# A change to a kernel

A Trainium2 kernel in raw Bass. Each change is traced through the code before it is run; then its result is given, and at the end why.

## The inputs

From the reference program:

~~~python
kernel_name = 'mk_prb_d1_jaxref_r8_5d4ddb'
_drawn_inputs = setup_inputs
def setup_inputs(seed: int=0):
    np.random.seed(seed)
    _w = jnp.asarray
    def _L0_attn_setup():
        import jax, jax.numpy as jnp
        import numpy as np
        B, S, D = (2, 256, 128)
        H, DH = (16, 64)
        SCALE = DH ** (-0.5)
        key = jax.random.key(seed)
        ks = jax.random.split(key, 5)
        def w(k, shape):
            return jax.random.normal(k, shape, dtype=jnp.float32) * 0.02
        return {'x': jax.random.normal(ks[0], (B, S, D), dtype=jnp.float32), 'Wq': w(ks[1], (D, H * DH)), 'Wk': w(ks[2], (D, H * DH)), 'Wv': w(ks[3], (D, H * DH)), 'Wo': w(ks[4], (H * DH, D)), 'bo': jnp.zeros((D,), dtype=jnp.float32)}
    _L0_attn_in = _L0_attn_setup()
    def _L0_ffn_setup():
        import jax, jax.numpy as jnp
        import numpy as np
        B, T, D, E = (4, 128, 128, 8)
        HD = 4 * D
        key = jax.random.key(seed)
        k1, k2, k3, k4 = jax.random.split(key, 4)
        std = 0.5 * D ** (-0.5)
        bound = 3.0 ** 0.5 * std
        x = jax.random.normal(k1, (B, T, D), dtype=jnp.float32)
        router_w = jax.random.normal(k2, (E, D), dtype=jnp.float32) * 0.02
        expert_fc = jax.random.uniform(k3, (E, D, HD), dtype=jnp.float32, minval=-bound, maxval=bound)
        expert_proj = jax.random.normal(k4, (E, D, HD), dtype=jnp.float32) * 0.02
        return {'x': x, 'router_w': router_w, 'expert_fc': expert_fc, 'expert_proj': expert_proj}
    _L0_ffn_in = _L0_ffn_setup()
    _d = {'L0_attn_x': _L0_attn_in['x'], 'L0_attn_Wq': _L0_attn_in['Wq'], 'L0_attn_Wk': _L0_attn_in['Wk'], 'L0_attn_Wv': _L0_attn_in['Wv'], 'L0_attn_Wo': _L0_attn_in['Wo'], 'L0_attn_bo': _L0_attn_in['bo'], 'L0_ffn_router_w': _L0_ffn_in['router_w'], 'L0_ffn_expert_fc': _L0_ffn_in['expert_fc'], 'L0_ffn_expert_proj': _L0_ffn_in['expert_proj']}
    _x0 = _d['L0_attn_x']
    _d['L0_attn_x'] = jax.random.normal(jax.random.fold_in(jax.random.key(seed), 1), (1, 2048, 128), dtype=_x0.dtype)
    del _x0
    return _d
def setup_inputs(seed=0):
    import zlib
    import numpy as np
    out = dict(_drawn_inputs(seed))
    spreads = {'L0_attn_bo': (0.0, 0.316)}
    factors = {'L0_attn_Wq': 8.0, 'L0_attn_Wk': 8.0, 'L0_attn_Wv': 8.0, 'L0_attn_Wo': 8.0}
    for name, (base, spread) in spreads.items():
        noise = np.random.default_rng([zlib.crc32(name.encode()), seed]).standard_normal(out[name].shape)
        drawn = base * np.exp(spread * noise) if base else spread * noise
        out[name] = jnp.asarray(drawn.astype(out[name].dtype))
    for name, factor in factors.items():
        out[name] = (out[name] * factor).astype(out[name].dtype)
    return out
~~~

## The kernel

This version passes the check below. Parts that the changes do not touch are left out, as marked.

~~~python
from contextlib import ExitStack
import numpy as np
import concourse.bass as bass
from concourse import mybir
F32 = mybir.dt.float32
F32R = mybir.dt.float32r
U32 = mybir.dt.uint32
I32 = mybir.dt.int32
ALU = mybir.AluOpType
ACT = mybir.ActivationFunctionType
AX = mybir.AxisListType
S, D, H, DH = 2048, 128, 16, 64
E, HD = 8, 512
P = 128
NT = S // P
QB = 512
JB = S // QB
TB = QB // P
PAIRS = H // 2
NB = PAIRS * JB
# ... lines 21 to 23 left out
class Lin:
    def __init__(self, off, coef=0, i=None):
        self.off, self.coef, self.i = off, (coef if i is not None else 0), i
    def __add__(self, k):
        return Lin(self.off + k, self.coef, self.i)
    def __sub__(self, k):
        return self + (-k)
    def __floordiv__(self, k):
        assert self.coef % k == 0
        return Lin(self.off // k, self.coef // k, self.i)
    def __mod__(self, k):
        assert self.coef % k == 0
        return self.off % k
    def place(self, a, r=0):
        v = a * self.off + r
        return v if self.i is None else self.i * (a * self.coef) + v
    def times(self, a, r=0):
        assert self.i is None or a * self.off + r >= 1
        return self.place(a, r)
def wait(eng, sem, value):
    if isinstance(value, int) and value <= 0:
        return
    eng.wait_ge(sem, value)
def address(eng, value):
    return value if isinstance(value, int) else eng.snap(value)
SQ = 32
# ... lines 50 to 61 stand in the diff
assert FETCH[0][0] >= TILE0 + TILES and len(SORT) == len(FETCH) == NT
def layer(nc, x, wq, wk, wv, wo, bo, router_wT, fc, projT, out):
    with ExitStack() as ctx:
        def sb(name, shape, dt=F32):
            return ctx.enter_context(nc.sbuf_tensor(name, shape, dt))
        def sem(name):
            return ctx.enter_context(nc.semaphore(name))
        def bank(name, n=1):
            return ctx.enter_context(nc.psum_tensor(name, [P, n * QB], F32))
        Y = sb("Y", [P, NT, D])
        xT, xhi, xlo = sb("xT", [P, S]), sb("xhi", [P, S], F32R), sb("xlo", [P, S], F32R)
        ident, ones = sb("ident", [P, P]), sb("ones", [P, P])
        own = [slice(0, DH), slice(DH, P)]
        other = [slice(DH, P), slice(0, DH)]
# ... lines 76 to 87 left out
        xn_rows = nc.dram_tensor("xn_rows", (S, D), F32, kind="Internal").ap()
        back = K1[0][0][:, :].bitcast(F32).rearrange("p (t d) -> p t d", d=D)
# ... lines 90 to 107 left out
        sorted_x = nc.dram_tensor("sorted_x", (TILES * P, D), F32, kind="Internal").ap()
        sorted_y = nc.dram_tensor("sorted_y", (TILES * P, D), F32, kind="Internal").ap()
# ... lines 110 to 112 left out
        part, den, row = (spare[0:r, k * SQ:(k + 1) * SQ] for k, r in enumerate((P, SQ, SQ)))
        parts = sb("parts", [SQ, P])
        rows_rd = nc.dram_tensor("rows_rd", (2, QB), F32, kind="Internal").ap()
        on = osb
        mx = sb("mx", [P, 2, UNITS])
        nm, mrow = sb("nm", [P, SQ], F32R), sb("mrow", [SQ, P], F32R)
        MB_all, SB_all = bank("MB", 3), bank("SB", 3)
        MB, SB = ([a[:, k * QB:(k + 1) * QB] for k in range(3)] for a in (MB_all, SB_all))
        OB, XB = bank("OB"), bank("XB")
        t_s, t_m, t_pv, t_q, t_k, t_v, t_den, t_wo = (
            sem(f"t_{n}") for n in ("s", "m", "pv", "q", "k", "v", "den", "wo"))
        a_e, a_o, a_q, a_k, a_w, a_v = (
            [sem("a_e0"), sem("a_e1")], *(sem(f"a_{n}") for n in ("o", "q", "k", "w", "v")))
        v_m, v_nm, v_mrow, v_q, v_k, v_w, v_rd, v_y = (
            sem(f"v_{n}") for n in ("m", "nm", "mrow", "q", "k", "w", "rd", "y"))
        sums = [[sem(f"sum{h}_{k}") for k in range(2)] for h in range(2)]
        g_on, g_k0, a_k0 = sem("g_on"), sem("g_k0"), sem("a_k0")
        d_one = [sem(f"d_one{k}") for k in range(2)]
        d_x, d_c = [sem(f"d_x{j}") for j in range(JB)], sem("d_c")
        v_half, v_mv, a_std, v_rs, v_xn, t_x, a_x, g_lo, g_y, g_i, g_z = (sem(n_) for n_ in (
            "v_half", "v_mv", "a_std", "v_rs", "v_xn", "t_x", "a_x", "g_lo", "g_y", "g_i", "g_z"))
        t_lg, t_rk, v_r, v_mask, v_slot, v_own = (
            sem(n_) for n_ in ("t_lg", "t_rk", "v_r", "v_mask", "v_slot", "v_own"))
        d_sort = [sem(f"d_sort{k}") for k in range(2)]
        d_tile, d_tok, v_tok, t_up, t_down, a_up, a_res, g_hid, d_res, d_back, v_back = (
            sem(n_) for n_ in ("d_tile", "d_tok", "v_tok", "t_up", "t_down", "a_up", "a_res", "g_hid", "d_res",
                               "d_back", "v_back"))
        d_q, d_nm = ([sem(f"d_{n}{k}") for k in range(QS)] for n in ("q", "nm"))
        d_k, d_w, d_wo = ([sem(f"d_{n}{k}") for k in range(2)] for n in ("k", "w", "wo"))
        d_k0 = [sem(f"d_k0{c}") for c in range(JB)]
        d_q0 = sem("d_q0_")
# ... lines 144 to 155 stand in the diff
            return (n, i - 3) if i >= 3 else (n - 1, i - 3 + UNITS)
        def on_dve(n):
            if n.off == NB - 1:
                return {t: [t] for t in range(1, NT)}
            first = 11 if n.off == 0 else 9 if n.off in (1, 2, 3, NB - 4, NB - 3, NB - 2) else 10
            return {NT: list(range(first, NT))}
        def on_pool(n, kt):
            return all(kt not in tiles for tiles in on_dve(n).values())
        def batches(kt):
            return {4: [(0, 4)], 8: [(4, 4)], 12: [(8, 4)], NT - 1: [(12, 3)]}.get(kt, [])
        def added(n, kt):
# ... lines 167 to 173 stand in the diff
            return []
        def schedule(eng, first, block, last):
            first()
            block(Lin(0))
            for n in range(1, NB):
                block(Lin(n))
            last()
        def before(n, limit):
# ... lines 182 to 193 stand in the diff
            wait(eng, d_k[pair % 2], (pair // 2).times(JB * KD, JB * KD))
        def k_chunks(pair, c):
            return (pair // 2 * JB + c) * KD
        def staging_free(eng, kind, *job):
            if kind == "k":
                pair, c = job
                if c % 2:
                    wait(eng, d_k[pair.off % 2], k_chunks(pair.off, c))
                else:
                    q_ready(eng, Lin((pair.off - 1) * JB + 2 + c // 2))
            else:
                n = job[0] - 2
                if n.off % JB in (1, 2) and n.off < NB - JB:
                    pair = n.off // JB + 1
# ... lines 208 to 210 left out
        def chunk(a, j):
            return a[:, j * TB:(j + 1) * TB, :]
# ... lines 213 to 216 left out
        def has_tile(n):
            return TILE0 <= n.off < TILE0 + TILES
        with nc.Block() as block:
            @block.sync
            def _(sp):
                def load_w(pair):
                    k, cols = pair % 2, bass.ds(address(sp, pair.place(P)), P)
                    wait(sp, t_v, pair.times(JB, -JB))
                    for n, w in enumerate((wq, wk, wv)):
                        sp.dma_start(wraw[k][:, n, :], w[:, cols]).then_inc(d_w[k], 16)
                def load_wo(pair):
                    rows = bass.ds(address(sp, pair.place(P)), P)
                    if pair.i is not None or pair.off:
                        wait(sp, t_wo, pair.times(JB, 1 - JB))
                    sp.dma_start(wo_s[pair % 2][:, :], wo[rows, :]).then_inc(d_wo[pair % 2], 16)
                def copy(dst, src, s):
                    sp.dma_start(dst.bitcast(F32), src.bitcast(F32)).then_inc(s, 16)
# ... lines 234 to 239 stand in the diff
                        copy(Q1[k][h][other[h], :], low[own[h], :], d_q[k])
                def spread_k(pair, c):
                    k, q = pair % 2, slice(c * QB, (c + 1) * QB)
                    wait(sp, v_k, pair.times(JB, c + 1 - JB))
                    for h in range(2):
                        copy(K1[k][h][own[h], q], high[own[h], :], d_k[k])
                        copy(K1[k][h][other[h], q], high[own[h], :], d_k[k])
                        copy(K2[k][h][own[h], q], low[own[h], :], d_k[k])
                def spread_k0(c):
                    q = slice(c * QB, (c + 1) * QB)
                    sp.wait_ge(a_k0, c + 1)
                    for h in range(2):
                        copy(K1[0][h][other[h], q], K1[0][h][own[h], q], d_k0[c])
                def spread_q0():
# ... lines 254 to 282 left out
                def load_sort(half):
                    sp.wait_ge(d_xn, 16 * JB)
                    if half == 0:
                        sp.wait_ge(v_slot, 1)
                    else:
                        sp.wait_ge(d_sort[0], 16 * NT // 2)
                    for k in range(2):
                        j = 2 * half + k
                        sp.dma_start(to_sort[k], xn_rows[j * QB:(j + 1) * QB, :].rearrange("(t p) d -> p t d", p=P))\
                          .then_inc(d_xb, 16)
# ... lines 293 to 300 left out
                def first():
                    xv = x.rearrange("o (t p) d -> p (o t) d", p=P)
                    for j in range(JB):
                        sp.dma_start(chunk(Y, j), chunk(xv, j)).then_inc(d_x[j], 16)
                    load_w(Lin(0))
# ... lines 306 to 310 left out
                    for j in range(JB):
                        sp.wait_ge(v_xn, j + 1)
                        sp.dma_start(xn_rows[j * QB:(j + 1) * QB, :].rearrange("(t p) d -> p t d", p=P), xn[j]).then_inc(d_xn, 16)
# ... lines 314 to 317 left out
                    load_w(Lin(1))
                    load_wo(Lin(0))
# ... lines 320 to 322 left out
                    spread_q(Lin(1))
# ... lines 324 to 327 left out
                    place_max(Lin(0))
                    sp.wait_ge(g_z, 4 + 2 * QS)
                    place_ones(1)
                def one(n):
                    pair = n // JB
                    if n % JB == 1 and n.off < NB - 2 * JB:
# ... lines 334 to 338 left out
                    for job in kv_job(n, AT_K[0]):
# ... lines 340 to 344 left out
                    if n.off == TILE0 - 1:
# ... lines 346 to 348 left out
                    if has_tile(n + 1):
                        load_tokens(n + 1 - TILE0)
                    for job in kv_job(n, AT_K[1]):
# ... lines 352 to 354 left out
                        load_sort(1)
                    if n % JB == 1 and n.off < NB - JB:
                        load_wo(pair + 1)
                    if has_tile(n):
                        store_tile(n - TILE0)
                    if n.off == TILE0 - 1:
                        sp.wait_ge(v_own, 1)
                    if has_tile(n + 1):
                        load_tile(n + 1 - TILE0)
                    if n.off < NB - 1:
                        place_max(n + 1)
                    if n.off < NB - 2:
                        spread_q(n + 2)
                def last():
# ... lines 369 to 375 stand in the diff
                        sp.wait_ge(v_y, NB + q)
                        sp.dma_start(ov[:, k:k + 1, :], Y[:, k:k + 1, :]).then_inc(d_out, 16)
                    sp.wait_ge(d_out, 16 * (JB - 1 + TB))
                schedule(sp, first, one, last)
            @block.gpsimd
            def _(pool):
                def add(n, kt, h):
                    a, done = acc[h][n % 2], sums[h][n % 2]
                    wait(pool, a_e[h], n.times(NT, kt + 1))
                    if kt == 1:
                        src = EX[h][0]
                    else:
                        wait(pool, done, added(n, kt - 1))
                        src = a
                    pool.tensor_tensor(a[:, :], src[:, :], EX[h][kt][:, :], ALU.add).then_inc(done, 1)
# ... lines 391 to 408 left out
                def sort_tokens(ks):
                    pool.wait_ge(v_slot, 1)
                    pool.wait_ge(d_res, 16)
                    for k in ks:
                        pool.wait_ge(d_xb, 32 * (k // (2 * TB) + 1))
                        pool.indirect_dma_start(sorted_x, indexed(k), to_sort[k // TB % 2][:, k % TB, :], None).then_inc(d_sort[2 * k // NT], 16)
                def fetch_results(ks):
                    pool.wait_ge(d_res, 16 * (TILES + 1))
                    pool.wait_ge(t_s, 2 * NT * FETCH[0][0])
                    for k in ks:
                        pool.indirect_dma_start(back[:, k, :], None, sorted_y, indexed(k)).then_inc(d_back, 16)
                def first():
# ... lines 421 to 450 left out
                    low_x(1)
                    pool.wait_ge(g_lo, 2)
                    low_x(2)
                    low_x(3)
                    pool.wait_ge(g_lo, 4)
                    for c in range(JB):
                        low_k0(c)
                    pool.wait_ge(g_k0, 2 * JB)
                    for z in q_zeros[4:] + k_zeros[2:]:
                        zero(z)
                    pool.wait_ge(g_z, 4 + 2 * QS)
                    pool.wait_ge(d_c, 32)
                    for j in range(JB):
# ... lines 464 to 469 stand in the diff
                        if kt == AT_UP + 1 and has_tile(n):
                            square(n - TILE0)
                        if on_pool(n, kt):
                            add(n, kt, 0)
                        add(n, kt, 1)
                        if (n.off, kt) in SORT:
# ... lines 476 to 482 stand in the diff
                    for h in range(2):
                        wait(act, t_s, n.times(2 * NT, 2 * kt + h + 1))
                        if n.off:
                            wait(act, t_pv, (n - 1).times(NT, NT))
                            wait(act, sums[h][(n - 1) % 2], added(n - 1, kt))
                        elif kt < JB and h == 1:
                            act.wait_ge(d_xn, 16 * JB)
                        act.activation(EX[h][kt][:, :], SB[bank_of(n, 2 * kt + h)][:, :], ACT.Exp).then_inc(a_e[h], 1)
                def split_w(pair):
                    k = pair % 2
                    wait(act, d_w[k], (pair // 2).times(48, 48))
                    wait(act, t_q, pair.times(JB, -JB))
                    act.activation(whi[k][:, :, :], wraw[k][:, 0:2, :], ACT.Copy).then_inc(a_w, 1)
                def high_q(m):
                    wait(act, t_q, m.times(1, 1))
                    if m.off == 1:
                        act.wait_ge(d_q0, 64)
                    else:
                        staging_free(act, "q", m)
                    act.activation(high[:, :], XB[:, :], ACT.Copy, scale=SCALE).then_inc(a_q, 1)
                def kv(kind, pair, c):
                    if kind == "k":
                        wait(act, t_k, pair.times(JB, c + 1))
                        staging_free(act, "k", pair, c)
                        act.activation(high[:, :], XB[:, :], ACT.Copy).then_inc(a_k, 1)
                    else:
                        wait(act, t_v, pair.times(JB, c + 1))
                        wait(act, t_pv, pair.times(NT * JB))
                        act.activation(V[:, c * TB:(c + 1) * TB, :].rearrange("p t d -> p (t d)"), XB[:, :],
                                       ACT.Copy).then_inc(a_v, 1)
# ... lines 513 to 544 left out
                def first():
# ... lines 546 to 548 left out
                    split_w(Lin(0))
                    root(1)
                    turned(0)
                    turned(1)
                    root(2)
                    root(3)
                    high_q0()
                    high_k0(0)
                    high_k0(1)
                    for p in range(UNITS // 2):
                        kind, c = BETWEEN.get(p, (None, 0))
                        if kind == "t":
                            turned(c)
                            copy_k0(c - 2)
# ... lines 563 to 570 stand in the diff
                    for kt in range(NT):
                        exps(n, kt)
                        for job in kv_job(n, kt):
                            kv(*job)
                        if has_tile(n):
                            if kt == AT_UP:
                                rectify(n - TILE0)
                            if kt == AT_DOWN:
# ... lines 579 to 586 stand in the diff
            @block.vector
            def _(dve):
                def maxima(m, i, u=None):
                    u = i if u is None else u
                    wait(dve, t_m, m.times(UNITS, i + 1))
                    dve.tensor_reduce(mx[:, m % 2, u:u + 1], MB[bank_of(m, i)][:, :], AX.X, ALU.max).then_inc(v_m, 1)
                def maxima_pair(p):
                    u = p % TB * JB + p // TB
                    dve.wait_ge(t_m, 2 * p + 2)
                    dve.tensor_reduce(mx[:, 0, u:u + TB * JB + 1:TB * JB], PAIR[p % 2].rearrange("p (a k) -> p a k", a=2), AX.X,
                                      ALU.max).then_inc(v_m, 2)
                def minus_max(m):
                    wait(dve, v_m, m.times(UNITS, UNITS))
                    if m.off == 0:
# ... lines 601 to 603 left out
                def turn_max(m):
                    wait(dve, v_nm, m.times(1, 1))
                    if not (m.i is None and m.off == 0):
                        old = m - 1
                        wait(dve, d_nm[old % QS], (old // QS).times(MD, MD))
                    for j in range(P // SQ):
                        squares = slice(j * SQ, (j + 1) * SQ)
                        ins = dve.transpose(mrow[:, squares].bitcast(F32), nm[squares, :].bitcast(F32))
                    ins.then_inc(v_mrow, 1)
                def add(n, kt):
# ... lines 614 to 620 left out
                    dve.tensor_tensor(a[:, :], src[:, :], EX[0][kt][:, :], ALU.add).then_inc(sums[0][n % 2], 1)
                def add_own(n, kt):
                    for t in on_dve(n).get(kt, []):
                        add(n, t)
# ... lines 625 to 628 left out
                def statistics(j):
                    tiles = range(j * TB, (j + 1) * TB)
                    dve.wait_ge(d_x[j], 16)
                    for k in tiles:
                        ins = dve.bn_stats(halves[:, k, :], Y[:, k, :])
# ... lines 634 to 638 left out
                def rows(j):
# ... lines 640 to 643 left out
                    for k in range(j * TB, (j + 1) * TB):
                        ins = dve.tensor_scalar(xn[j][:, k - j * TB, :], Y[:, k, :], mean_var[:, k, 0:1], rstd[:, k:k + 1],
# ... lines 646 to 668 left out
                def rank(part):
                    if part == 0:
                        count_tokens()
                    elif part == 1:
                        first_tiles()
                    else:
                        find_slots()
                def count_tokens():
# ... lines 677 to 680 left out
                    step(dve.tensor_tensor_scan(cum[:, :, :].rearrange("p e t -> p (e t)"),
                                                gate[:, :, :].rearrange("p e t -> p (e t)"),
                                                total[:, :, :].rearrange("p e t -> p (e t)"), 0.0, ALU.mult, ALU.add))
                    dve.wait_ge(v_mask, 2)
                    step(dve.tensor_tensor(place[:, :, :], place[:, :, :], cum[:, :, :], ALU.add))
                    step(dve.tensor_tensor(place[:, :, :], place[:, :, :], total[:, :, :], ALU.subtract))
                def first_tiles():
                    step(dve.tensor_tensor(total[:, :, :], cum[:, :, NT - 1:NT].to_broadcast([P, E, NT]),
                                           under(tokens_in[:, :], E), ALU.is_gt))
                    step(dve.tensor_reduce(tiles_of[:, :], total[:, :, :], AX.X, ALU.add))
                    step(dve.tensor_tensor_scan(end[:, :], one_e[:, :], tiles_of[:, :], 0.0, ALU.mult, ALU.add))
                    step(dve.tensor_tensor(first_tile[:, :], end[:, :], tiles_of[:, :], ALU.subtract))
                    step(dve.scalar_tensor_tensor(out=place[:, :, :], in0=over(first_tile[:, :], NT), scalar=float(P),
                                                  in1=place[:, :, :], op0=ALU.mult, op1=ALU.add))
                def find_slots():
                    step(dve.tensor_tensor(place[:, :, :], place[:, :, :], mask[:, :, :], ALU.mult))
                    step(dve.tensor_reduce(top[:, :], place[:, :, :].rearrange("p e t -> p t e"), AX.X, ALU.add))
                    dve.tensor_copy(slot[:, :], top[:, :]).then_inc(v_slot, 1)
                def find_owners():
                    step(dve.tensor_tensor(past[:, :, :], over(tile_no[:, :], E), under(end[:, :], TILES), ALU.is_ge))
                    step(dve.tensor_reduce(owner[:, :], past[:, :, 0:E - 1], AX.X, ALU.add))
                    dve.tensor_reduce(owner_i[:, :], owner[:, :].unsqueeze(2), AX.X, ALU.max).then_inc(v_own, 1)
                def turn_tokens(r):
# ... lines 704 to 713 stand in the diff
                                             op0=ALU.mult, op1=ALU.subtract).then_inc(v_q, 1)
                def low_k(pair, c):
                    wait(dve, a_k, pair.times(JB, c + 1))
                    dve.tensor_tensor(low[:, :], XB[:, :], high[:, :], ALU.subtract).then_inc(v_k, 1)
                def fold_sums(n, h):
                    wait(dve, sums[h][n % 2], added(n, NT - 1))
                    if h == 0:
                        wait(dve, g_on, n.times(1))
                    else:
                        wait(dve, v_part, n.times(2, 1))
                    dve.transpose(turned[:, :], acc[h][n % 2][:, :]).then_inc(v_turn, 1)
                    wait(dve, v_turn, n.times(2, h + 1))
                    dve.tensor_reduce(part[:, h * QB // SQ:(h + 1) * QB // SQ], turned[:, :].rearrange("p (t k) -> p t k", k=SQ),
                                      AX.X, ALU.add).then_inc(v_part, 1)
                def sum_parts(n, step):
                    if step in (1, 2):
                        wait(dve, v_part, n.times(2, 2))
                        for j in (2 * step - 2, 2 * step - 1):
                            ins = dve.transpose(parts[:, j * SQ:(j + 1) * SQ], part[j * SQ:(j + 1) * SQ, :])
                        ins.then_inc(v_parts, 1)
                    if step == 3:
                        wait(dve, v_parts, n.times(2, 2))
                        dve.tensor_reduce(den[:, :], parts[:, :].rearrange("t (j b) -> t b j", j=P // SQ), AX.X, ALU.add)                           .then_inc(v_den, 1)
                    if step == 4:
                        wait(dve, v_den, n.times(1, 1))
                        wait(dve, d_row, n.times(16))
# ... lines 740 to 747 stand in the diff
                    statistics(0)
                    rows(0)
                    statistics(1)
                    low_w(Lin(0))
                    rows(1)
                    statistics(2)
                    statistics(3)
                    rows(2)
                    rows(3)
                    for p in range(UNITS // 2):
                        maxima_pair(p)
                        if p == 1:
                            low_q0()
                        kind, c = BETWEEN.get(p - 1, (None, 0))
# ... lines 762 to 773 stand in the diff
                        for h in range(2):
                            for m, u in units(n, kt, h):
                                maxima(m, u)
                        if 0 < n.off < NB - 1:
                            late = n.off - 1 in LATE
                            if late and kt == 1:
                                fold_sums(n - 1, 1)
                            sum_parts(n - 1, kt - late)
                        for kind, pair, c in kv_job(n, kt):
                            if kind == "k":
                                low_k(pair, c)
# ... lines 785 to 805 stand in the diff
                            find_owners()
                        if n.off not in LATE:
                            fold_sums(n, 1)
# ... lines 809 to 821 stand in the diff
                        dve.scalar_tensor_tensor(out=y, in0=LAST[q // 2][h][:, q * P:(q + 1) * P], scalar=rd[:, 2 * q + h:2 * q + h + 1],
                                                 in1=y, op0=ALU.mult, op1=ALU.add).then_inc((v_y0, v_y)[h], 1)
                    dve.wait_ge(t_den, 1)
                    dve.reciprocal(rd[:, 0:2 * TB], XB[:, 0:2 * TB]).then_inc(v_rd, 1)
                    dve.wait_ge(v_rd, 1)
                    sum_head(0, 0)
                    for q in range(TB):
                        if q + 1 < TB:
                            sum_head(q + 1, 0)
                        sum_head(q, 1)
                schedule(dve, first, one, last)
            @block.tensor
            def _(pe):
                freed = [(a_x, JB)]
# ... lines 836 to 854 left out
                def ranks():
                    take_spare(v_mask, 2)
                    pe.wait_ge(g_i, 6)
                    pe.wait_ge(v_mask, 1)
                    chosen = mask[:, :, :].rearrange("p e t -> p (e t)")
                    pe.matmul(XB[:, 0:NT * E], before_p[:, :], chosen, start=True, stop=True)
                    pe.matmul(XB[:, NT * E:2 * NT * E], ones[:, :], chosen, start=True, stop=True).then_inc(t_rk, 1)
# ... lines 862 to 874 left out
                def high_scores(n, kt, h):
# ... lines 876 to 879 left out
                    elif bank_of(n, 2 * kt + h) == 2:
# ... lines 881 to 884 left out
                def low_scores(n, kt, h):
# ... lines 886 to 889 left out
                    pe.matmul(SB[bank_of(n, 2 * kt + h)][:, :], K2[par][h][:, keys], Q2[k][h][:, :],
                              start=False, stop=True).then_inc(t_s, 1)
                def max_unit(m, i, u=None):
# ... lines 893 to 896 left out
                    if m.off > 1 or i >= 3:
                        wait(pe, v_m, m0.times(UNITS, i0 + 1))
                    elif i == 0:
                        pe.wait_ge(v_q, 1)
                    else:
                        pe.wait_ge(v_m, UNITS - 2)
# ... lines 903 to 907 left out
                def max_pair(p):
                    q, c = p % TB, p // TB
                    wait(pe, v_m, 2 * p - 2)
# ... lines 911 to 937 left out
                def make_q(m, bank=XB):
                    if bank is XB:
                        take_spare(v_q, m.times(1, 1))
                    wait(pe, v_w, (m // JB).times(1, 1))
                    split_product(0, (m // JB) % 2, m % JB, bank).then_inc(t_q, 1)
                def make_kv(kind, pair, c, bank=XB):
                    if kind == "k":
                        if bank is XB:
                            take_spare(v_k, pair.times(JB, c + 1 - JB))
                        wait(pe, v_w, pair.times(1, 1))
                        split_product(1, pair % 2, c, bank).then_inc(t_k, 1)
                    else:
                        take_spare(a_v, pair.times(JB, c + 1))
                        wait(pe, d_w[pair % 2], (pair // 2).times(48, 48))
                        for k in range(TB):
                            tok = slice((c * TB + k) * P, (c * TB + k + 1) * P)
                            mm = pe.matmul(XB[:, k * P:(k + 1) * P], xT[:, tok], wraw[pair % 2][:, 2, :],
                                           start=True, stop=True)
                        mm.then_inc(t_v, 1)
                def project(n):
                    take_spare(v_y, n.times(1, 1))
                    pair = n // JB
                    wait(pe, g_on, n.times(1, 1))
                    wait(pe, d_wo[pair % 2], (pair // 2).times(16, 16))
                    for q in range(TB):
                        mm = pe.matmul(XB[:, q * P:(q + 1) * P], on[:, q * P:(q + 1) * P], wo_s[pair % 2][:, :],
                                       start=True, stop=True)
                    mm.then_inc(t_wo, 1)
                def first():
                    pe.wait_ge(g_i, 4)
                    def first_k(c):
# ... lines 969 to 971 left out
                        make_kv("k", Lin(0), c, START[c])
# ... lines 973 to 976 left out
                        pe.matmul(START_Q[:, :], whi[0][:, 0, :], xhi[:, q], start=True, stop=False)
                        pe.matmul(START_Q[:, :], wlo[0][:, 0, :], xhi[:, q], start=False, stop=False)
                        turn_x(1)
                        pe.wait_ge(g_lo, 1)
                        pe.matmul(START_Q[:, :], whi[0][:, 0, :], xlo[:, q], start=False, stop=True).then_inc(t_q, 1)
                    turn_x(0)
                    first_q()
                    first_k(0)
                    first_k(1)
                    for p in range(UNITS // 2):
                        max_pair(p)
                        kind, c = BETWEEN.get(p, (None, 0))
                        if kind == "t":
# ... lines 990 to 997 stand in the diff
                            logits(c)
                    for u in range(MIDDLE):
# ... lines 1000 to 1005 stand in the diff
                        for h in range(2):
                            if not start or 2 * kt + h >= FIRST_S:
                                high_scores(n, kt, h)
# ... lines 1009 to 1016 stand in the diff
                            if kt == AT_DOWN:
# ... lines 1018 to 1031 stand in the diff
                    n = Lin(NB - 1)
                    take_spare(v_rd, 1)
                    for h in range(2):
                        wait(pe, sums[h][n % 2], added(n, NT - 1))
                    for q in range(TB):
                        for h in range(2):
                            mm = pe.matmul(XB[:, 2 * q + h:2 * q + h + 1], acc[h][n % 2][:, q * P:(q + 1) * P], ones[:, 0:1],
                                           start=True, stop=True)
                    mm.then_inc(t_den, 1)
                    pe.wait_ge(a_o, NB)
                    pe.wait_ge(v_m, UNITS * NB)
                    for q in range(TB):
                        for h in range(2):
                            mm = pe.matmul(LAST[q // 2][h][:, q * P:(q + 1) * P], osb[own[h], q * P:(q + 1) * P],
                                           wo_s[(PAIRS - 1) % 2][own[h], :], start=True, stop=True)
                        if q % 2:
                            mm.then_inc(t_wo, 1)
                schedule(pe, first, one, last)
def kernel(L0_attn_x, L0_attn_Wq, L0_attn_Wk, L0_attn_Wv, L0_attn_Wo, L0_attn_bo, L0_ffn_router_w, L0_ffn_expert_fc,
# ... lines 1051 to 1060 left out
    aps = [nc.dram_tensor(n, a.shape, mybir.dt.from_np(a.dtype), kind="ExternalInput").ap() for n, a in ins.items()]
    out = nc.dram_tensor("out", (1, S, D), F32, kind="ExternalOutput").ap()
# ... lines 1063 to 1065 left out
~~~

## The check

Each version is built for the chip and then run in the instruction-level simulator with its race detector on. The run must end, and the outputs must be finite and agree with the reference within bounds. A version can fail by a data race, a semaphore race, a deadlock, NaN or inf, wrong values, a read of memory that it has not written, or a refusal by the build. The simulator fills memory that was never written with NaN and refuses most reads of bytes that still belong to an earlier tile.

## Change 1, to the kernel above

~~~diff
--- before.py
+++ after.py
@@ -50,12 +50,11 @@
 LEAD = 8
 UNITS = 2 * TB * JB
 QS = 2
-AT_WO, AT_ON = 13, 6
-AT_V, AT_K, AT_LOW = (1, 2, 6, 8), (2, 8), 5
-AT_TOK, AT_UP, AT_DOWN = 8, 4, 11
+AT_Q, AT_WO, AT_ON = 14, 13, 6
+AT_V, AT_K, AT_LOW = (1, 2, 6, 8), (2, 7), 5
+AT_UP, AT_DOWN = 4, 11
 TILES = NT + E - 1
 TILE0 = 5
-AT_RANK = 1
 SORT = [(1, kt) for kt in (2, 4, 6, 8, 10, 12)] + [(2, kt) for kt in (2, 4, 13, 14)] + [(3, kt) for kt in (2, 4, 6, 8, 10, 12)]
 FETCH = [(n, kt) for n in (NB - 4, NB - 3) for kt in (2, 4, 6, 8, 10, 12)] + [(NB - 2, kt) for kt in (2, 4, 6, 8)]
 LATE = (0, 1, 2, 3, NB - 4, NB - 3)
@@ -144,12 +143,19 @@
         v_y0 = sem("v_y0")
         v_turn, v_part, v_parts, v_den, v_row, d_row, d_rd = (
             sem(n_) for n_ in ("v_turn", "v_part", "v_parts", "v_den", "v_row", "d_row", "d_rd"))
-        d_out, d_xn, d_xb = sem("d_out"), sem("d_xn"), sem("d_xb")
+        d_out, d_xn, d_xb, g_back = sem("d_out"), sem("d_xn"), sem("d_xb"), sem("g_back")
         TD = P // SQ * 16
         QD, KD, MD = 6 * 16, 6 * 16, 2 * 16
         def units(n, kt, h):
-            u = 2 * kt + h
-            return [(n + 1, u)] if n.off < NB - 1 and (n.off or u >= MIDDLE) else []
+            g = 2 * kt + h
+            if n.off == NB - 1:
+                return []
+            if n.off:
+                return [(n + 1, g)]
+            p, twice = g - LEAD, LEAD - MIDDLE
+            if p < 0:
+                return []
+            return [(n + 1, MIDDLE + 2 * p), (n + 1, MIDDLE + 2 * p + 1)] if p < twice else [(n + 1, MIDDLE + twice + p)]
         def bank_of(n, i):
             return (UNITS * n.off + i) % 3
         def ring_before(n, i):
@@ -167,7 +173,7 @@
             return (n // 2).times(NT - 1, max(kt, 1))
         def kv_job(n, kt):
             j, pair = n.off % JB, n // JB
-            if j == 0 and n.off and kt in AT_V:
+            if j == 0 and kt in AT_V:
                 return [("v", pair, AT_V.index(kt))]
             if j in (1, 2) and n.off < NB - JB and kt in AT_K:
                 return [("k", pair + 1, 2 * (j - 1) + AT_K.index(kt))]
@@ -182,12 +188,12 @@
             return n.i is not None or n.off < limit
         def q_ready(eng, m):
             wait(eng, d_q[m % QS], (m // QS).times(QD, QD))
-        BETWEEN = {0: ("t", 2), 2: ("t", 3), 3: ("k", 2), 4: ("v", 0), 5: ("k", 3), 6: ("q", 1), 7: ("r", 0), 8: ("r", 1),
-                   9: ("v", 1), 10: ("r", 2), 11: ("v", 2), 12: ("r", 3), 13: ("v", 3)}
+        BETWEEN = {0: ("t", 2), 2: ("t", 3), 5: ("k", 2), 6: ("q", 1), 7: ("r", 0), 8: ("k", 3), 9: ("r", 1), 10: ("r", 2),
+                   11: ("r", 3)}
         TX = [MB[0], MB[1], XB, XB]
         START_Q, START = MB[2], [OB, SB[2], OB, SB[2]]
         PAIR = [a[:, 0:2 * QB] for a in (MB_all, SB_all)]
-        EARLY, MIDDLE = 3, 5
+        MIDDLE = 3
         FIRST_S = 3
         LAST = [SB[0:2], MB[0:2]]
         def k_ready(eng, pair):
@@ -234,6 +240,7 @@
                 def spread_q(m):
                     k = m % QS
                     wait(sp, v_q, m.times(1, 1))
+                    wait(sp, t_s, 2 * NT * (m.off - 1))
                     for h in range(2):
                         copy(Q1[k][h][own[h], :], high[own[h], :], d_q[k])
                         copy(Q2[k][h][own[h], :], high[own[h], :], d_q[k])
@@ -369,7 +376,7 @@
                     ov = out.rearrange("o (t p) d -> p (o t) d", p=P)
                     for j in range(JB - 1):
                         sp.wait_ge(v_y, NB - JB + j + 1)
-                        sp.wait_ge(v_back, j + 1)
+                        sp.wait_ge(g_back, j + 1)
                         sp.dma_start(chunk(ov, j), chunk(Y, j)).then_inc(d_out, 16)
                     for q in range(TB):
                         k = NT - TB + q
@@ -464,6 +471,8 @@
                         pool.wait_ge(v_xn, j + 1)
                         pool.tensor_tensor(chunk(Y, j), chunk(Y, j), under(bob[:, :], TB), ALU.add).then_inc(g_y, 1)
                 def one(n):
+                    if n.off == 0:
+                        pool.wait_ge(v_slot, 1)
                     for kt in range(1, NT):
                         if kt == AT_ON and not (n.i is None and n.off == 0):
                             normalise(n - 1)
@@ -476,7 +485,12 @@
                             sort_tokens((SORT.index((n.off, kt)),))
                         if (n.off, kt) in FETCH:
                             fetch_results((FETCH.index((n.off, kt)),))
-                schedule(pool, first, one, lambda: None)
+                def last():
+                    pool.wait_ge(d_back, 16 * NT)
+                    pool.wait_ge(v_y, NB - 1)
+                    for j in range(JB - 1):
+                        pool.tensor_tensor(chunk(Y, j), chunk(Y, j), chunk(back, j), ALU.add).then_inc(g_back, 1)
+                schedule(pool, first, one, last)
             @block.scalar
             def _(act):
                 def exps(n, kt):
@@ -563,8 +577,6 @@
                         elif kind == "k":
                             high_k0(c)
                             copy_k0(c)
-                        elif kind == "v":
-                            kv("v", Lin(0), c)
                         elif kind == "q":
                             high_q(Lin(c))
                 def one(n):
@@ -579,8 +591,8 @@
                                 take_result(n - TILE0)
                         if kt == 0 and n % JB == 0 and n.off < NB - JB:
                             split_w(n // JB + 1)
-                    if n.off < NB - 2:
-                        high_q(n + 2)
+                        if n.off < NB - 2 and kt == AT_Q:
+                            high_q(n + 2)
                     if n.off < NB - 1:
                         take_o(n)
                 schedule(act, first, one, lambda: take_o(Lin(NB - 1)))
@@ -704,10 +716,10 @@
                     wait(dve, d_tok, r.times(TD, TD))
                     wait(dve, t_up, r.times(1))
                     dve.transpose(tokT[:, :], tok[:, :]).then_inc(v_tok, 1)
-                def take_back(n, j):
+                def take_back():
                     dve.wait_ge(d_back, 16 * NT)
-                    wait(dve, v_y, n.times(1))
-                    dve.tensor_tensor(chunk(Y, j), chunk(Y, j), chunk(back, j), ALU.add).then_inc(v_back, 1)
+                    dve.wait_ge(v_y, NB - 2)
+                    dve.tensor_tensor(chunk(Y, JB - 1), chunk(Y, JB - 1), chunk(back, JB - 1), ALU.add).then_inc(v_back, 1)
                 def low_q(m):
                     wait(dve, a_q, m.times(1, 1))
                     dve.scalar_tensor_tensor(out=low[:, :], in0=XB[:, :], scalar=SCALE, in1=high[:, :],
@@ -740,8 +752,8 @@
                         dve.reciprocal(row[:, :], den[:, :]).then_inc(v_row, 1)
                 def sum_up(n):
                     wait(dve, t_wo, n.times(1, 1))
-                    if n.off == NB - 2:
-                        dve.wait_ge(v_back, JB)
+                    if n.off == 0:
+                        dve.wait_ge(g_y, JB)
                     y = Y[:, (n % JB) * TB:(n % JB + 1) * TB, :].rearrange("p t d -> p (t d)")
                     dve.tensor_tensor(y, XB[:, :], y, ALU.add).then_inc(v_y, 1)
                 def first():
@@ -762,12 +774,12 @@
                         if kind == "q":
                             low_q(Lin(c))
                     minus_max(Lin(0))
-                    for u in range(EARLY):
-                        maxima(Lin(1), u)
-                        if u == 0:
-                            turn_max(Lin(0))
+                    turn_max(Lin(0))
                     choose()
-                    for u in range(EARLY, MIDDLE):
+                    maxima(Lin(1), 0)
+                    for part in range(3):
+                        rank(part)
+                    for u in range(1, MIDDLE):
                         maxima(Lin(1), u)
                 def one(n):
                     for kt in range(NT):
@@ -785,21 +797,15 @@
                         if kt == AT_LOW and n % JB == 0 and n.off < NB - JB:
                             low_w(n // JB + 1)
                         add_own(n, kt)
-                        if n.off == 0 and kt == AT_RANK:
-                            for part in range(3):
-                                rank(part)
-                        if has_tile(n + 1) and kt == AT_TOK:
-                            turn_tokens(n + 1 - TILE0)
-                        if kt == AT_WO:
-                            if n.off == 0:
-                                dve.wait_ge(g_y, JB)
-                            else:
-                                sum_up(n - 1)
+                        if n.off < NB - 2 and kt == AT_Q:
+                            low_q(n + 2)
+                        if n.off == NB - 1 and kt == AT_WO:
+                            sum_up(n - 1)
                     if n.off < NB - 1:
                         minus_max(n + 1)
                         turn_max(n + 1)
-                        if n.off < NB - 2:
-                            low_q(n + 2)
+                        if n.off:
+                            sum_up(n - 1)
                         add_own(n, NT)
                         fold_sums(n, 0)
                         if n.off == 0:
@@ -809,13 +815,14 @@
                         if n.off == NB - 2:
                             for part in range(1, 5):
                                 sum_parts(n, part)
-                            for j in range(JB):
-                                take_back(n, j)
+                            take_back()
+                        if has_tile(n + 1):
+                            turn_tokens(n + 1 - TILE0)
                 def last():
                     def sum_head(q, h):
                         y = Y[:, NT - TB + q, :]
                         if h == 0:
-                            dve.wait_ge(v_back, JB)
+                            dve.wait_ge(v_back, 1)
                             dve.wait_ge(t_wo, NB + q // 2)
                         else:
                             dve.wait_ge(v_y0, q + 1)
@@ -990,8 +997,6 @@
                             turn_x(c)
                         elif kind == "k":
                             first_k(c)
-                        elif kind == "v":
-                            make_kv("v", Lin(0), c)
                         elif kind == "q":
                             make_q(Lin(c))
                         elif kind == "r":
@@ -1000,6 +1005,7 @@
                         max_unit(Lin(1), u)
                     for g in range(FIRST_S):
                         high_scores(Lin(0), g // 2, g % 2)
+                    ranks()
                 def one(n):
                     start = n.i is None and n.off == 0
                     for kt in range(NT):
@@ -1009,8 +1015,6 @@
                             low_scores(n, kt, h)
                             for m, u in units(n, kt, h):
                                 max_unit(m, u)
-                        if start and kt == AT_RANK:
-                            ranks()
                         if has_tile(n):
                             if kt == AT_UP:
                                 expert_up(n - TILE0)
@@ -1018,14 +1022,16 @@
                                 expert_down(n - TILE0)
                         for job in kv_job(n, kt):
                             make_kv(*job)
-                        if kt == AT_WO and not start:
+                        if n.off < NB - 2 and kt == AT_Q:
+                            make_q(n + 2)
+                        if n.off == NB - 1 and kt == AT_WO:
                             project(n - 1)
                         if n.off == NB - 1:
                             for tile, tiles in batches(kt):
                                 times_v(n, tile, tiles)
-                    if n.off < NB - 2:
-                        make_q(n + 2)
                     if n.off < NB - 1:
+                        if not start:
+                            project(n - 1)
                         times_v(n, 0, NT)
                 def last():
                     times_v(Lin(NB - 1), NT - 1, 1)
~~~

### Trace

**Step 1, inventory.**
- Constants: `AT_Q = 14` added, second `AT_K` 8→7, `AT_TOK` and `AT_RANK` gone.
- `g_back` added. `units` for block 0 starts at g=8 and doubles up. `kv_job` includes n=0 for v.
- `BETWEEN` loses its v jobs; k2 goes to 5 and k3 to 8. `EARLY` removed, `MIDDLE` becomes 3.
- `spread_q` gains a `t_s` wait. The output DMA waits on `g_back`.
- Pool: `v_slot` wait in block 0, and a `last` adding `back` to Y chunks 0..2.
- ACT: v branch removed, `high_q` at kt 14.
- DVE: `take_back` handles chunk 3 only. `g_y` wait moves into `sum_up(0)`. `rank` moves to `first`, `low_q` to kt 14, `sum_up` and `turn_tokens` to block end.
- PE: v branch removed, `ranks()` ends `first`, `make_q` at kt 14, `project` at block end.

**Step 2, max units of block 0.** `first` does u=0,1,2. With LEAD 8 and MIDDLE 3, `twice`=5. g=8 gives 3,4; g=9 gives 5,6; g=12 gives 11,12; g=13 gives p=5, unit 13; g=31 gives 31. Every unit occurs once and in order, so `v_m` still counts units. Unit 3 waits for `v_m` 33, unit 4 for 34, unit 5 for 35. DVE issues units 0..2 in `first` and the rest in PE's order. Does a pair deadlock? Unit 4 needs only unit 1, so it does not. Banks for u=0,1,2 are 2,0,1. Bank 2 was `START_Q` (`v_q` 1). Banks 0 and 1 held pair 14, and `v_m` 30 is reached after it.

**Step 3, startup table.** `max_pair(p)` uses K chunk p//4. Chunk 2 is needed at p=8 and made after p=5; chunk 3 is needed at p=12 and made after p=8. Transposes of chunks 2 and 3 (after p=0 and p=2) precede both. k2 reuses OB after k0, and k3 reuses SB[2] after k1; `first_k`'s waits are left out, but the order of k chunks is unchanged. ACT, DVE and PE all read the same table. XB users become t2, t3, q1 and ranks, the last two through `take_spare`.

**Step 4, ranking moved.** PE issues three max units, three high scores, then `ranks()`, which waits on `v_mask` 1 and `g_i` 6. DVE order is `minus_max(0)`, `turn_max(0)`, `choose()`, `maxima(1,0)`, then rank. Could high scores wait for something DVE gives only after rank? The max row comes from `turn_max(0)`, before `choose`; units 0..2 on PE need at most `v_m` 30. There is no loop. Pool waits for `v_slot` only after its `first`, so `g_i`, `g_lo`, `g_z` and `g_y` are already issued. What the rank scratch may share memory with is left out; rank runs earlier than before and pool's adds now wait for it.

**Step 5, V in block 0.** PE makes v chunks at kt 1,2,6,8; ACT's `kv` runs at the same kts. `t_pv` wait is 0. The first `take_spare` waits for `v_mask` 2, given by `count_tokens` in DVE's `first`. `load_w(2)` at n=1 waits for `t_v` 4, reached at kt 8 of block 0, which precedes PE's block 1.

**Step 6, early Q.** `make_q(n+2)` at kt 14 reads `whi[(m//4)%2]`. For m=4 (block 2) the split came at n=0 and low part at kt 5. For pair 2, the split at n=4 waits for `t_q` 4, which includes q3 from block 1.
Is Q slot n%2 overwritten while block n still scores? Low part is now ready before kt 15. The new line `wait(sp, t_s, 2 * NT * (m.off - 1))` asks for 32(n+1) with m=n+2: all scores of block n. For m=1 it is 0; m=31 asks 960, the end of block 29. Max units of n ran in block n-1. The slot is protected.
Staging `high`/`low`: order stays k(2), k(7), q(14). Even k waits for q(n+1) via `q_ready`, odd k for `d_k`. The q branch's lines are partly left out, yet its predecessor is the same job as before. DVE writes `low` only after `a_q` or, for k, `a_k`, hence after ACT's staging wait.

**Step 7, does the later `t_s` wait block SP?** It is SP's last action in one(n). PE first needs Q(n+2) in block n+1's max units, after issuing all block n scores. ACT at kt 14 of block n needs Q(n+1), spread in one(n-1), which needs only block n-1, or, in blocks with K jobs, the K chunk of kt 7, which SP spreads in one(n) ahead of that `spread_q`. No cycle.

**Step 8, `project` at block end.** `load_wo(pair+1)` at n=4·pair+1 waits for `t_wo` = 4·pair+1, i.e. `project(n-1)`, now after kt 15. For n=5: SP stalls until PE finishes `project(4)`, after block 5's kt 15. PE needs `g_on` 5, from pool kt 6; K spreads and the lines at 340 to 354 precede `load_wo`; XB needs `v_q` for q7, whose staging K spread is also earlier. After `load_wo` come `store_tile`, `load_tile`, `place_max(6)` and `spread_q(7)`, all first needed later. It advances.
`on` is `osb`: can `take_o(n)` overwrite it under `project(n-1)`? PE issues `project` before `times_v(n)`, and the Trainium skill's TensorE page says matmuls complete in program order, so a wait on block n's `t_pv` also covers the project. `take_o`'s own waits are not printed.

**Step 9, DVE block end.** Order is `minus_max`, `turn_max`, `sum_up(n-1)`, `add_own`, folds, `turn_tokens`. PE's project needs `v_q` (kt 14) and `g_on` n, whose inputs are DVE steps up to kt 5. PE does not need later DVE work of block n there. `sum_up(0)` at n=1 waits for `g_y` 4 before touching Y, replacing the removed wait. In block 31, both sides use kt 13 for n-1=30.
`turn_tokens(r)` ends block n; `load_tokens(r)` is before `load_wo` in SP; `expert_up` needs it at kt 4 of n+1. For tile 0 that is end of block 4, use in block 5. `t_up` r comes from kt 4 of block n.

**Step 10, results.** `take_back` ends block 30: `d_back` 256 follows fetches up to (30,8); `v_y` 30 holds after `sum_up(29)`. Chunk 3 was last written by `sum_up(27)`; `sum_head` waits for `v_back` 1, the only increment. Pool's `last` waits for `v_y` 31, meaning `sum_up(30)`, so chunks 0,1,2 (blocks 28,29,30) are final. DVE then writes only chunk 3. `g_back` reaches 3, and SP waits 1,2,3. Operands are fp32 SBUF, legal on GpSimd. `back` is K1[0][0], idle since pair 6.

**Step 11, weighing.** No count or order breaks in printed lines. The riskiest new access is the spread into Q slot n%2 while block n may score; the new `t_s` wait closes it. Remaining doubt rests on unseen aliases of rank scratch and unseen waits in `take_o`. The forecast is a pass.

Verdict before the run: it passes the check (chance of passing: 82 in 100).

### Result

The version failed with a data race.

~~~text
PsumBankConflict: PSUM bank conflict (core 0): PE WRITE(SB) and the earlier DVE READ(SB) both use PSUM bank 3, partitions 0-31, and nothing orders them: the earlier instruction is DVE instruction #72 and engine PE is only synchronized with DVE instructions through #71.
Prior Instruction I-8677 : DVE TensorReduce out=[dt.float32@mx_set+15:[[64, 128], [16, 2]]] in=[dt.float32@SB_set:[[1536, 128], [512, 2], [1, 512]]] op=AluOpType.max axis=AxisListType.X  update:S[v_m]+=2
Current Instruction I-12649 :  PE Matmult wait:S[d_q0]>=96 out=[dt.float32@SB_set:[[1536, 128], [1, 512]]] in=[dt.float32r@Q1_00_set:[[512, 128], [1, 512]], dt.float32r@K1_00_set:[[2048, 128], [1, 128]]] start_tensor_calc=True stop_tensor_calc=False tile_size=(128, 128) tile_position=(0, 0) 
~~~

## Trying a fix

The message pairs a PE write to `SB` bank 3 with DVE instruction #72. That instruction is `maxima_pair(15)`: u = 15 % 4 * 4 + 15 // 4 = 15, its input is the two-bank `PAIR[1]` view of `SB_all`, and it raises `v_m` by 2, to 32. The write is `high_scores(Lin(0), 0, 0)` in PE's `first`. Before the change, units 3 and 4 of `max_unit(Lin(1), u)` waited for `v_m` 33 and 34, so the last pair was read before any score. `MIDDLE = 3` leaves units 0 to 2, which wait for at most `UNITS - 2` = 30, only pair 14. Step 2 cleared the `MB` banks and missed `SB`. The repair must supply `v_m` 32 before the score loop; one wait there covers banks 3 and 4 and keeps `MIDDLE = 3`.

~~~diff
--- before.py
+++ after.py
@@ -1004,4 +1004,5 @@
                     for u in range(MIDDLE):
                         max_unit(Lin(1), u)
+                    pe.wait_ge(v_m, UNITS)
                     for g in range(FIRST_S):
                         high_scores(Lin(0), g // 2, g % 2)
~~~

The wait puts both banks of pair 15 behind its read. It cannot block: PE issues every pair before it, and DVE reaches count 32 before `minus_max(Lin(0))`, with no need of scores or `ranks()`. The extra increment of `maxima(Lin(1), 0)` follows the counted 32, because `minus_max(Lin(0))` waits for them. The other startup banks keep their waits. The remaining risk is a second fault in the moved ranking, projection or left-out aliases, which the early stop could have hidden. Chance of passing: 80 in 100.

The patched version passed the check.

The run confirms that one wait for `v_m` 32 ends the reported conflict and that the simulator finds no other fault; the patched version was not run on a chip. The patch cures the fault and keeps `MIDDLE = 3` and the rest of the change. It gives up the overlap of PE's first two scores, in banks 3 and 4, with the last pair's reduce, which the banks forbid, and holds the third score behind the same wait. The try's "The other startup banks keep their waits" guesses in part at left-out lines of `high_scores` and `first_k`.

## Why change 1 failed

The rule comes from the message and the Trainium skill's PSUM page: a TensorE write and a VectorE read that overlap in one bank and quadrant raise `PSUM_COLLISION` and can return wrong data. Before the change, the waits of units 3 and 4 inside `first` protected banks 3 and 4 as a side effect. On a chip the two accesses would collide where they overlap in time; a score that landed before the reduce had started would make it read scores in place of the last pair's products. This was not run there.

The trace in hindsight. Step 2 left the score banks out. It checked "Banks 0 and 1 held pair 14, and `v_m` 30 is reached after it" for the MB ring only, and listed the waits of units 3, 4 and 5 without asking which access the old `MIDDLE` had guarded by issuing units 3 and 4 inside `first`.

Step 4 then used "units 0..2 on PE need at most `v_m` 30" to exclude a deadlock, where the same number was evidence of missing cover. `PAIR = [a[:, 0:2 * QB] for a in (MB_all, SB_all)]`, `maxima_pair`'s `then_inc(v_m, 2)` and the three `high_scores` right after the shortened loop were enough to raise the question. Some waits inside `high_scores` are left out, so they belonged among the doubts of Step 11.

Step 11's "No count or order breaks in printed lines" is therefore false, and its riskiest access, the Q slot spread, was not the fault reported; the patched version passed with that spread unchanged.

To carry over. When instructions that wait are removed from an engine's queue or moved later in it, take the highest value they waited for on each semaphore. Then check every access behind their old place on that engine, and on other engines behind waits for its increments from there on, whatever the bank or memory, up to a remaining wait that covers the same increments.
